# A change to a kernel

A Trainium2 kernel in Tile for eight cores. Each change is traced through the code before it is run; then its result is given, and at the end why.

## The inputs

From the reference program:

~~~python
kernel_name = 'mk_macaron_d1_jaxref_r4_5dcc6d'
~~~

The reference program's inputs, by name, type and shape, before any split over the cores:

~~~text
L0_attn_x: bfloat16 [2, 2048, 256]
L0_attn_Wq: bfloat16 [256, 256]
L0_attn_bq: bfloat16 [256]
L0_attn_Wk: bfloat16 [256, 256]
L0_attn_bk: bfloat16 [256]
L0_attn_Wv: bfloat16 [256, 256]
L0_attn_bv: bfloat16 [256]
L0_attn_Wo: bfloat16 [256, 256]
L0_attn_bo: bfloat16 [256]
L0_ffn_router_w: bfloat16 [4, 256]
L0_ffn_rn_g: bfloat16 [256]
L0_ffn_rn_b: bfloat16 [256]
L0_ffn_w1: bfloat16 [4, 256, 512]
L0_ffn_ln_g: bfloat16 [4, 512]
L0_ffn_ln_b: bfloat16 [4, 512]
L0_ffn_w2: bfloat16 [4, 512, 256]
L0_ffn_on_g: bfloat16 [256]
L0_ffn_on_b: bfloat16 [256]
~~~

## The kernel

This version passes the check below.

~~~python
import numpy as np
import ml_dtypes
from contextlib import ExitStack
import concourse.bass as bass
import concourse.tile as tile
from concourse import mybir
from concourse.libnrt import TRN2_NUM_CORES_PER_NODE, PhysicalAddress, get_dma_mask_from_physical, logical_to_physical_core_id
BF = mybir.dt.bfloat16
F32 = mybir.dt.float32
AF = mybir.ActivationFunctionType
ALU = mybir.AluOpType
AX = mybir.AxisListType
P = 128
D = 256
E = 4
HF = 512
NT = 4
EPS = 1e-5
def input_shard_spec():
    return {"L0_attn_x": ("core_a", ("core_b", "hbm"), None)}
N_ENG = 8
def _route(logical, node):
    phys = logical_to_physical_core_id(logical, node, trn_type="TRN2")
    rank = logical % 8
    root = logical_to_physical_core_id(logical - rank, node, trn_type="TRN2")
    legal = get_dma_mask_from_physical(phys, root)
    eng = [e for e in range(16) if legal >> e & 1][:N_ENG]
    assert len(eng) == N_ENG, (len(eng), phys, root)
    pa = PhysicalAddress.from_phys(root)
    return phys, (rank, pa.rid, pa.pnc, sum(1 << e for e in eng))
def _routes():
    tables = [dict(_route(lg, node) for lg in range(TRN2_NUM_CORES_PER_NODE)) for node in range(2)]
    same = tables[0] == tables[1]
    n = TRN2_NUM_CORES_PER_NODE * (1 if same else 2)
    def pick(arm):
        return tables[0 if same else arm.node_id_4 & 1][arm.pa.phys]
    return n, pick
def _consts():
    ident = np.eye(P)
    causal = (np.arange(P)[:, None] <= np.arange(P)[None, :]).astype(np.float64)
    blk = (np.arange(P)[:, None] // 16 == np.arange(P)[None, :] // 16).astype(np.float64)
    e0 = np.zeros((P, P))
    e0[0, :] = 1.0
    rt = (np.arange(P)[:, None] % 16 == np.arange(16)[None, :]).astype(np.float64)
    c = np.concatenate([ident, causal, blk, e0, rt], axis=1)
    return c.astype(ml_dtypes.bfloat16)
def _prefix_tables():
    out = np.zeros((8, P, P))
    for me in range(8):
        for r in range(8):
            if r // 4 == me // 4 and r < me:
                for n in range(16):
                    out[me, r * 16 + n, n::16] = 1.0
    return out.astype(ml_dtypes.bfloat16)
def kernel(tc, ins, outs):
    nc = tc.nc
    out = outs[0]
    x_d = ins["L0_attn_x"]
    consts_d = nc.inline_tensor(_consts(), name="consts")
    pref_d = nc.inline_tensor(_prefix_tables(), name="prefix")
    nc.scalar.preload_act_table_set("natural_log_exp_and_others")
    with ExitStack() as ctx:
        cp = ctx.enter_context(tc.tile_pool(name="cp", bufs=1))
        wk = ctx.enter_context(tc.tile_pool(name="wk", bufs=2))
        ps = ctx.enter_context(tc.tile_pool(name="ps", bufs=1, space=bass.MemoryType.PSUM))
        def bank(tag):
            return ps.tile([P, 512], F32, tag=tag, name=tag, bufs={"m": 4, "o": 2, "y": 2}[tag])
        def tbank(tag):
            return bank(tag)[:].bitcast(BF)
        pinned = [False]
        def mm(*args, **kw):
            i = nc.tensor.matmul(*args, **kw)
            if pinned[0]:
                tc.keep_in_program_order(i)
        def tr(*args, **kw):
            i = nc.tensor.transpose(*args, **kw)
            if pinned[0]:
                tc.keep_in_program_order(i)
        xb = cp.tile([P, NT, D], BF, name="xb")
        nc.sync.dma_start(out=xb[:], in_=x_d[0].rearrange("(t p) d -> p t d", p=P))
        cst = cp.tile([P, 4 * P + 16], BF, name="cst")
        nc.scalar.dma_start(out=cst[:], in_=consts_d[:, :])
        ident, causal, blk, e0 = (cst[:, i * P:(i + 1) * P] for i in range(4))
        rt = cst[:, 512:528]
        prm = cp.tile([16, P], BF, name="prm")
        nc.scalar.dma_start(out=prm[0:8], in_=ins["L0_ffn_router_w"].rearrange("e (k p) -> (e k) p", p=P))
        bt = cp.tile([P, HF], BF, name="bt")
        for e in range(E):
            nc.scalar.dma_start(out=bt[32 * e:32 * e + 1], in_=ins["L0_ffn_ln_b"][e:e + 1])
        w1 = cp.tile([P, E, 2, HF], BF, name="w1")
        for e in range(2):
            nc.sync.dma_start(out=w1[:, e], in_=ins["L0_ffn_w1"][e].rearrange("(k p) h -> p k h", p=P))
        nc.sync.dma_start(out=w1[:, 2:4].rearrange("p e k h -> p (e k) h"), in_=ins["L0_ffn_w1"][2:4].rearrange("e (k p) h -> p (e k) h", p=P))
        nc.gpsimd.dma_start(out=prm[8:10], in_=ins["L0_ffn_rn_g"].rearrange("(k p) -> k p", p=P))
        nc.gpsimd.dma_start(out=prm[10:12], in_=ins["L0_ffn_rn_b"].rearrange("(k p) -> k p", p=P))
        nc.gpsimd.dma_start(out=prm[12:14], in_=ins["L0_attn_bq"].rearrange("(k p) -> k p", p=P))
        nc.gpsimd.dma_start(out=prm[14:16], in_=ins["L0_attn_bk"].rearrange("(k p) -> k p", p=P))
        gb = cp.tile([P, E, HF], BF, name="gb")
        nc.sync.dma_start(out=gb[:].rearrange("p e h -> p (e h)"), in_=ins["L0_ffn_ln_g"].rearrange("e h -> (e h)").partition_broadcast(P))
        w2 = cp.tile([P, E, 4, D], BF, name="w2")
        nc.sync.dma_start(out=w2[:].rearrange("p e c d -> p (e c) d"), in_=ins["L0_ffn_w2"].rearrange("e (c p) d -> p (e c) d", p=P))
        ong = cp.tile([P, D], BF, name="ong")
        onb = cp.tile([P, D], BF, name="onb")
        bob = cp.tile([P, D], BF, name="bob")
        nc.sync.dma_start(out=ong[:], in_=ins["L0_ffn_on_g"][:].partition_broadcast(P))
        nc.sync.dma_start(out=onb[:], in_=ins["L0_ffn_on_b"][:].partition_broadcast(P))
        nc.sync.dma_start(out=bob[:], in_=ins["L0_attn_bo"][:].partition_broadcast(P))
        wat = cp.tile([P, 4, 2, D], BF, name="wat")
        for i, n in enumerate(("Wk", "Wv", "Wq", "Wo")):
            nc.sync.dma_start(out=wat[:, i], in_=ins["L0_attn_" + n].rearrange("(o p) d -> p o d", p=P))
        kvb = cp.tile([P, 512], BF, name="kvb")
        nc.sync.dma_start(out=kvb[:, 0:256], in_=ins["L0_attn_bk"][:].partition_broadcast(P))
        nc.sync.dma_start(out=kvb[:, 256:512], in_=ins["L0_attn_bv"][:].partition_broadcast(P))
        pid = nc.sync.partition_id()
        rw = cp.tile([P, P], BF, name="rw")
        nc.sync.dma_start(out=rw[:], in_=pref_d[bass.ds(pid, 1), :, :].rearrange("o p f -> (o p) f"))
        eps_t = cp.tile([P, 1], F32, name="eps_t")
        nc.vector.memset(eps_t[:], EPS)
        ones = cp.tile([P, 1], BF, name="ones")
        nc.vector.memset(ones[:], 1.0)
        rneg = cp.tile([P, E, P], BF, name="rneg")
        amat = cp.tile([P, E, P], BF, name="amat")
        nc.vector.memset(rneg[:], 0.0)
        for e in range(E):
            nc.vector.memset(rneg[32 * e:32 * e + 1, e], -1.0)
        stdt = cp.tile([P, 4, 2, P], BF, name="stdt")
        nc.vector.memset(stdt[:].rearrange("p a j q -> p (a j q)"), 0.0)
        onef = cp.tile([P, P], F32, name="onef")
        nc.vector.memset(onef[:], 1.0 / D)
        thr = cp.tile([P, 4, 4], F32, name="thr")
        nc.gpsimd.memset(thr[:], 0.0)
        for i in range(1, 4):
            nc.gpsimd.memset(thr[:, i, 0:i], 1e-37)
        def rsqrt(dst, src, scale=1.0):
            n = src.shape[-1]
            ln = wk.tile([P, n], F32, tag="ln%d" % n, name="ln", bufs=3)
            nc.scalar.activation(out=ln[:], in_=src, func=AF.Ln, bias=eps_t[:], scale=scale)
            nc.scalar.activation(out=dst, in_=ln[:], func=AF.Exp, scale=-0.5)
        def ln_a(src, hf):
            ts = [2 * hf, 2 * hf + 1]
            st = wk.tile([P, 2, 6], F32, tag="st", name="st")
            mv = wk.tile([P, 2, 2], F32, tag="mv", name="mv")
            r1 = wk.tile([P, 2], F32, tag="r1", name="r1")
            for j, t in enumerate(ts):
                nc.vector.bn_stats(out=st[:, j], in_=src[:, t])
                nc.vector.bn_aggr(out=mv[:, j], in_=st[:, j])
            rsqrt(r1[:], mv[:, :, 1])
            h = wk.tile([P, 2, D], BF, tag="h", name="h")
            for j, t in enumerate(ts):
                nc.vector.tensor_scalar(out=h[:, j], in0=src[:, t], scalar1=mv[:, j, 0:1], scalar2=r1[:, j:j + 1], op0=ALU.subtract, op1=ALU.mult)
            return h, mv, r1
        def ln_b(h):
            hT = wk.tile([P, 2, 256], BF, tag="hT", name="hT")
            tp = tbank("m")
            for j in range(2):
                for k in range(2):
                    tr(tp[:, k * 256 + j * P:k * 256 + (j + 1) * P], h[:, j, k * P:(k + 1) * P], ident)
            nc.scalar.copy(out=hT[:].rearrange("p a b -> p (a b)"), in_=tp[:, 0:512])
            return hT
        def ln_ratio(mv, r1):
            u = wk.tile([P, 2], F32, tag="u", name="u")
            ratio = wk.tile([P, 2], F32, tag="ratio", name="ratio")
            nc.vector.tensor_tensor(out=u[:], in0=mv[:, :, 1], in1=r1[:], op=ALU.mult)
            nc.vector.tensor_tensor(out=u[:], in0=u[:], in1=r1[:], op=ALU.mult)
            rsqrt(ratio[:], u[:])
            return ratio
        def gather(cc, hf, x3, allx, outv):
            sl = slice(2 * hf, 2 * hf + 2)
            n_arms, arms = _routes()
            for arm in tc.SwitchCoreId([mybir.EngineType.Pool, mybir.EngineType.SP], n=n_arms):
                rank, rid, pnc, mask = arms(arm)
                if rank == 0:
                    cc.wait_entry_barrier(synchronizes=[allx[:, :, sl]])
                    nc.sync.dma_start(out=outv[:, 0, sl], in_=x3[:, sl])
                    cc.wait_inc(cc.sems[hf], 7 * N_ENG, acquire=[allx[:, 1:8, sl]])
                    for t in range(2 * hf, 2 * hf + 2):
                        nc.sync.dma_start(out=outv[:, 1:8, t], in_=allx[:, 1:8, t])
                else:
                    cc.remote_dma(allx[:, rank, sl], x3[:, sl], remote_sem=cc.sems[hf], pid=pnc, routing_id=rid, dma_engine_mask=mask)
        w1c = cp.tile([P, E, 2, HF], BF, name="w1c")
        msum = cp.tile([P, E, 2], F32, name="msum")
        mneg = cp.tile([P, E, 2], F32, name="mneg")
        def centre(e):
            for k in range(2):
                if (e, k) in ((0, 0), (2, 0), (3, 0)):
                    nc.vector.tensor_reduce(out=msum[:, e, k:k + 1], in_=w1[:, e, k], axis=AX.X, op=ALU.add)
                else:
                    junk = wk.tile([P, HF], BF, tag="junk", name="junk")
                    nc.scalar.activation(out=junk[:], in_=w1[:, e, k], func=AF.Copy, accum_out=msum[:, e, k:k + 1])
            nc.vector.tensor_scalar(out=mneg[:, e], in0=msum[:, e], scalar1=-1.0 / HF, scalar2=None, op0=ALU.mult)
            for k in range(2):
                if e < 2:
                    nc.vector.tensor_scalar(out=w1c[:, e, k], in0=w1[:, e, k], scalar1=mneg[:, e, k:k + 1], scalar2=None, op0=ALU.add)
                else:
                    nc.gpsimd.tensor_scalar(out=w1c[:, e, k], in0=w1[:, e, k], scalar1=mneg[:, e, k:k + 1], scalar2=1.0, op0=ALU.add, op1=ALU.mult)
        w1g = cp.tile([P, E, 2, HF], BF, name="w1g")
        gram = cp.tile([P, E, 3, P], BF, name="gram")
        w1ts = {}
        def prep_t(e):
            w1t = wk.tile([P, 4, 2, P], BF, tag="w1t", name="w1t", bufs=3)
            w1ts[e] = w1t
            tp = tbank("y")
            for c in range(4):
                for k in range(2):
                    tr(tp[:, (c * 2 + k) * P:(c * 2 + k + 1) * P], w1c[:, e, k, c * P:(c + 1) * P], ident)
            nc.scalar.copy(out=w1t[:].rearrange("p c k f -> p (c k f)"), in_=tp[:, 0:1024])
        def prep_g(e):
            w1t = w1ts[e]
            ga = bank("m")
            for c in range(4):
                mm(ga[:, 0:256], lhsT=w1t[:, c, 1], rhs=w1t[:, c].rearrange("p k f -> p (k f)"), start=(c == 0), stop=(c == 3))
            for c in range(4):
                mm(ga[:, 256:384], lhsT=w1t[:, c, 0], rhs=w1t[:, c, 0], start=(c == 0), stop=(c == 3))
            nc.scalar.copy(out=gram[:, e, 1:3].rearrange("p a f -> p (a f)"), in_=ga[:, 128:384])
            nc.scalar.activation(out=gram[:, e, 0], in_=ga[:, 0:128], func=AF.Copy, scale=2.0)
        def prep_w(e):
            for k in range(2):
                wp = bank("m")
                if k == 0:
                    mm(wp[:], lhsT=amat[:, e], rhs=w1c[:, e, 0], start=True, stop=True)
                else:
                    mm(wp[:], lhsT=rneg[:, e], rhs=w1c[:, e, 0], start=True, stop=False)
                    mm(wp[:], lhsT=ident, rhs=w1c[:, e, 1], start=False, stop=True)
                nc.vector.tensor_tensor(out=w1g[:, e, k], in0=wp[:], in1=gb[:, e], op=ALU.mult)
            row = slice(32 * e, 32 * e + 1)
            nc.gpsimd.tensor_copy(out=w1g[row, e, 0], in_=bt[row])
        zero = cp.tile([P, 512], BF, name="zero")
        nc.vector.memset(zero[:], 0.0)
        for i in range(14):
            mm(bank("m")[:], lhsT=zero[:, 0:P], rhs=zero[:], start=True, stop=True)
        def spread(hT, eng):
            hx = wk.tile([P, E, 256], BF, tag="hx", name="hx")
            eng.tensor_copy(out=hx[:], in_=hT[:, 0:1].to_broadcast([P, E, 256]))
            return hx
        h0 = ln_a(xb, 0)
        centre(0)
        hT0 = ln_b(h0[0])
        prep_t(0)
        par = cp.tile([P, 2], F32, name="par")
        nc.vector.tensor_tensor(out=amat[:], in0=rneg[:], in1=ident.unsqueeze(1).to_broadcast([P, E, P]), op=ALU.add)
        hx0 = spread(hT0, nc.vector)
        h1 = ln_a(xb, 1)
        centre(1)
        prep_g(0)
        hT1 = ln_b(h1[0])
        hx1 = spread(hT1, nc.vector)
        centre(2)
        prep_t(1)
        centre(3)
        nc.vector.tensor_reduce(out=par[:], in_=blk.rearrange("p (g j f) -> p j g f", j=2, f=16), axis=AX.XY, op=ALU.max)
        ln1 = [(hT0, hx0, lambda: ln_ratio(h0[1], h0[2]), h0[2]), (hT1, hx1, lambda: ln_ratio(h1[1], h1[2]), h1[2])]
        cb = whl = xT = ong5 = onb5 = bqkf = bkp = None
        def params():
            nonlocal cb, whl, xT, ong5, onb5, bqkf, bkp
            prt = tbank("o")
            tr(prt[:, 0:16], prm[:], ident[0:16, 0:16])
            prf = cp.tile([P, 16], F32, name="prf")
            nc.vector.tensor_copy(out=prf[:], in_=prt[:, 0:16])
            prb = cp.tile([P, 12], BF, name="prb")
            nc.vector.tensor_copy(out=prb[:], in_=prf[:, 0:12])
            wrf = prf[:, 0:8].rearrange("p (e k) -> p k e", k=2)
            wrb = prb[:, 0:8].rearrange("p (e k) -> p k e", k=2)
            rnb = prb[:, 10:12]
            bqkf = prf[:, 12:16].rearrange("p (a k) -> p a k", k=2)
            wg = cp.tile([P, 2, E], F32, name="wg")
            for k in range(2):
                nc.vector.tensor_scalar(out=wg[:, k], in0=wrf[:, k], scalar1=prf[:, 8 + k:9 + k], scalar2=None, op0=ALU.mult)
            cb_ps = bank("o")
            for k in range(2):
                mm(cb_ps[:, 0:4], lhsT=rnb[:, k:k + 1].to_broadcast([P, P]), rhs=wrb[:, k], start=(k == 0), stop=(k == 1))
            for k in range(2):
                mm(cb_ps[:, 4:8], lhsT=onef[:], rhs=wg[:, k], start=(k == 0), stop=(k == 1))
            cb = cp.tile([P, 8], F32, name="cb")
            nc.vector.tensor_copy(out=cb[:], in_=cb_ps[:, 0:8])
            wgc = cp.tile([P, 2, E], F32, name="wgc")
            nc.vector.tensor_tensor(out=wgc[:], in0=wg[:], in1=cb[:, 4:8].unsqueeze(1).to_broadcast([P, 2, E]), op=ALU.subtract)
            whl = cp.tile([P, 2, 2, E], BF, name="whl")
            nc.vector.tensor_copy(out=whl[:, 0], in_=wgc[:])
            nc.vector.tensor_tensor(out=whl[:, 1], in0=wgc[:], in1=whl[:, 0], op=ALU.subtract)
            xT = cp.tile([P, 2, 512], BF, name="xT")
            tp = tbank("m")
            for t in range(NT):
                for k in range(2):
                    tr(tp[:, k * 512 + t * P:k * 512 + (t + 1) * P], xb[:, t, k * P:(k + 1) * P], ident)
            nc.scalar.copy(out=xT[:].rearrange("p a b -> p (a b)"), in_=tp[:, 0:1024])
            ong5 = cp.tile([P, D], F32, name="ong5")
            onb5 = cp.tile([P, D], F32, name="onb5")
            nc.gpsimd.tensor_scalar(out=ong5[:], in0=ong[:], scalar1=0.5, scalar2=0.0, op0=ALU.mult, op1=ALU.add)
            nc.gpsimd.tensor_scalar(out=onb5[:], in0=onb[:], scalar1=0.5, scalar2=0.0, op0=ALU.mult, op1=ALU.add)
            bkp = cp.tile([P, 2], F32, name="bkp")
        def ffn(get_ln, src_b5, done, first, flush=None, hooks={}):
            hx, aas, gts, lns, accs, grs, vps = {}, {}, {}, {}, {}, {}, {}
            def quad(hf, e):
                hT = lns[hf][0]
                up = bank("m")
                mm(up[:, 0:256], lhsT=gram[:, e, 2], rhs=hT[:, 0], start=True, stop=False)
                mm(up[:, 0:256], lhsT=gram[:, e, 0], rhs=hT[:, 1], start=False, stop=True)
                mm(up[:, 256:512], lhsT=gram[:, e, 1], rhs=hT[:, 1], start=True, stop=True)
                tt = wk.tile([P, 2, 256], BF, tag="tt", name="tt", bufs=4)
                nc.vector.tensor_tensor(out=tt[:].rearrange("p k f -> p (k f)"), in0=up[:], in1=hT[:].rearrange("p k f -> p (k f)"), op=ALU.mult)
                if hf not in vps:
                    vps[hf] = bank("o")
                for j in range(2):
                    for k in range(2):
                        mm(vps[hf][:, j * 4 + e:j * 4 + e + 1], lhsT=tt[:, k, j * P:(j + 1) * P], rhs=ones[:], start=(k == 0), stop=(k == 1))
            def std(hf):
                ph = hf if first else 2 + hf
                ln = wk.tile([P, 8], F32, tag="lns", name="lns")
                nc.scalar.activation(out=ln[:], in_=vps[hf][:, 0:8], func=AF.Ln, bias=eps_t[:], scale=1.0 / HF)
                nc.scalar.activation(out=stdt[:, ph].rearrange("p j (e q) -> p j e q", q=32)[:, :, :, 0], in_=ln[:].rearrange("p (j e) -> p j e", j=2), func=AF.Exp, scale=0.5)
                sp = tbank("m")
                for j in range(2):
                    tr(sp[:, j * P:(j + 1) * P], stdt[:, ph, j], ident)
                for e in range(E):
                    row = slice(32 * e, 32 * e + 1)
                    if e % 2:
                        nc.vector.tensor_copy(out=hx[hf][row, e], in_=sp[row, 0:256])
                    else:
                        nc.scalar.copy(out=hx[hf][row, e], in_=sp[row, 0:256])
                gr = wk.tile([P, 2, E], F32, tag="gr", name="gr")
                nc.scalar.activation(out=gr[:].rearrange("p j e -> p (j e)"), in_=ln[:], func=AF.Exp, scale=-0.5)
                grs[hf] = gr
            def scales(hf):
                nc.vector.tensor_tensor(out=grs[hf][:], in0=grs[hf][:], in1=gts[hf][:], op=ALU.mult)
            def w1_part(u):
                hf, e = divmod(u, 4)
                hT = lns[hf][0]
                a = wk.tile([P, 4, 256], BF, tag="a", name="a", bufs=4)
                aas[u] = a
                for b in range(2):
                    hid = bank("m")
                    for cc in range(2):
                        c = 2 * b + cc
                        mm(hid[:, cc * 256:(cc + 1) * 256], lhsT=w1g[:, e, 1, c * P:(c + 1) * P], rhs=hT[:, 1], start=True, stop=False)
                        mm(hid[:, cc * 256:(cc + 1) * 256], lhsT=w1g[:, e, 0, c * P:(c + 1) * P], rhs=hx[hf][:, e], start=False, stop=True)
                    dst = a[:, 2 * b:2 * b + 2].rearrange("p c f -> p (c f)")
                    if b == 0:
                        nc.scalar.activation(out=dst, in_=hid[:], func=AF.Relu)
                    else:
                        nc.vector.tensor_scalar(out=dst, in0=hid[:], scalar1=0.0, scalar2=None, op0=ALU.max)
            def router(hf):
                hT, _, get_ratio, r1 = lns[hf]
                ratio = get_ratio()
                lgp = bank("y")
                for j in range(2):
                    n = 0
                    for k in range(2):
                        lhs = xT[:, k, (2 * hf + j) * P:(2 * hf + j + 1) * P] if first else hT[:, k, j * P:(j + 1) * P]
                        for s in range(2):
                            mm(lgp[:, j * 4:(j + 1) * 4], lhsT=lhs, rhs=whl[:, s, k], start=(n == 0), stop=(n == 3))
                            n += 1
                if first:
                    rr = wk.tile([P, 2], F32, tag="rr", name="rr")
                    nc.vector.tensor_tensor(out=rr[:], in0=ratio[:], in1=r1[:], op=ALU.mult)
                else:
                    rr = ratio
                lg = wk.tile([P, 2, E], F32, tag="lg", name="lg")
                nc.vector.tensor_tensor(out=lg[:], in0=lgp[:, 0:8].rearrange("p (t e) -> p t e", e=4), in1=rr[:].unsqueeze(2).to_broadcast([P, 2, E]), op=ALU.mult)
                nc.vector.tensor_tensor(out=lg[:], in0=lg[:], in1=cb[:, 0:4].unsqueeze(1).to_broadcast([P, 2, E]), op=ALU.add)
                mx = wk.tile([P, 2], F32, tag="mx", name="mx")
                nc.vector.tensor_reduce(out=mx[:], in_=lg[:], axis=AX.X, op=ALU.max)
                nc.vector.tensor_tensor(out=lg[:], in0=lg[:], in1=mx[:].unsqueeze(2).to_broadcast([P, 2, E]), op=ALU.subtract)
                ex = wk.tile([P, 2, E], F32, tag="ex", name="ex")
                nc.scalar.activation(out=ex[:], in_=lg[:], func=AF.Exp)
                df = wk.tile([P, 2, 4, 4], F32, tag="df", name="df")
                for j in range(2):
                    nc.vector.tensor_tensor(out=df[:, j], in0=lg[:, j].unsqueeze(2).to_broadcast([P, 4, 4]), in1=lg[:, j].unsqueeze(1).to_broadcast([P, 4, 4]), op=ALU.subtract)
                nc.vector.tensor_tensor(out=df[:], in0=df[:], in1=thr[:].unsqueeze(1).to_broadcast([P, 2, 4, 4]), op=ALU.is_ge)
                wins = wk.tile([P, 2, E], F32, tag="wins", name="wins")
                nc.vector.tensor_reduce(out=wins[:], in_=df[:], axis=AX.X, op=ALU.add)
                zs = wk.tile([P, 2], F32, tag="zs", name="zs")
                nc.vector.tensor_reduce(out=zs[:], in_=ex[:], axis=AX.X, op=ALU.add)
                gt = wk.tile([P, 2, E], F32, tag="gt", name="gt")
                nc.vector.scalar_tensor_tensor(out=gt[:], in0=wins[:], scalar=2.5, in1=ex[:], op0=ALU.is_ge, op1=ALU.mult)
                s2 = wk.tile([P, 2], F32, tag="s2", name="s2")
                nc.vector.tensor_reduce(out=s2[:], in_=gt[:], axis=AX.X, op=ALU.add)
                nc.vector.scalar_tensor_tensor(out=s2[:], in0=zs[:], scalar=1e-8, in1=s2[:], op0=ALU.mult, op1=ALU.add)
                nc.vector.reciprocal(out=s2[:], in_=s2[:])
                nc.vector.tensor_tensor(out=gt[:], in0=gt[:], in1=s2[:].unsqueeze(2).to_broadcast([P, 2, E]), op=ALU.mult)
                gts[hf] = gt
            def w2_part(u):
                hf, e = divmod(u, 4)
                if e == 0:
                    accs[hf] = wk.tile([P, 2, D], F32, tag="acc", name="acc")
                acc, gt, a = accs[hf], grs[hf], aas[u]
                ob = bank("o")
                os_ = [ob[:, 0:256], ob[:, 256:512]]
                for j in range(2):
                    for c in range(4):
                        mm(os_[j], lhsT=a[:, c, j * P:(j + 1) * P], rhs=w2[:, e, c], start=(c == 0), stop=(c == 3))
                for j in range(2):
                    if e == 0:
                        nc.scalar.activation(out=acc[:, j], in_=os_[j], func=AF.Copy, scale=gt[:, j, e:e + 1])
                    elif e < 3 and u != 6:
                        tmp = wk.tile([P, D], F32, tag="tmp", name="tmp", bufs=4)
                        nc.scalar.activation(out=tmp[:], in_=os_[j], func=AF.Copy, scale=gt[:, j, e:e + 1])
                        nc.gpsimd.tensor_tensor(out=acc[:, j], in0=tmp[:], in1=acc[:, j], op=ALU.add)
                    else:
                        nc.vector.scalar_tensor_tensor(out=acc[:, j], in0=os_[j], scalar=gt[:, j, e:e + 1], in1=acc[:, j], op0=ALU.mult, op1=ALU.add)
                if e == 3:
                    st = wk.tile([P, 2, 6], F32, tag="st", name="st")
                    mv = wk.tile([P, 2, 2], F32, tag="mv", name="mv")
                    r1 = wk.tile([P, 2], F32, tag="r1o", name="r1o")
                    for j in range(2):
                        nc.vector.bn_stats(out=st[:, j], in_=acc[:, j])
                        nc.vector.bn_aggr(out=mv[:, j], in_=st[:, j])
                    rsqrt(r1[:], mv[:, :, 1])
                    for j in range(2):
                        nc.vector.scalar_tensor_tensor(out=acc[:, j], in0=acc[:, j], scalar=mv[:, j, 0:1], in1=ong5[:], op0=ALU.subtract, op1=ALU.mult)
                        done(2 * hf + j, acc[:, j], r1[:, j:j + 1], src_b5)
                    flush(hf)
            pinned[0] = False
            lns[0] = get_ln(0)
            hx[0] = lns[0][1]
            if first:
                lns[1] = get_ln(1)
                hx[1] = lns[1][1]
                for e in range(E):
                    quad(0, e)
                    quad(1, e)
                    if e < 3:
                        prep_g(e + 1)
                    if e < 2:
                        prep_t(e + 2)
                        prep_w(e)
                std(0)
                w1_part(0)
                std(1)
                params()
                nc.vector.tensor_scalar(out=bkp[:], in0=bqkf[:, 1], scalar1=par[:, 1:2], scalar2=None, op0=ALU.mult)
                router(0)
                scales(0)
                prep_w(2)
                w1_part(1)
                router(1)
                scales(1)
                prep_w(3)
            else:
                for e in range(3):
                    quad(0, e)
                lns[1] = get_ln(1)
                hx[1] = lns[1][1]
                quad(0, 3)
                quad(1, 0)
                std(0)
                quad(1, 1)
                w1_part(0)
                quad(1, 2)
                router(0)
                scales(0)
                quad(1, 3)
                w1_part(1)
                std(1)
                router(1)
                scales(1)
            pinned[0] = True
            for u in range(8):
                if u + 2 < 8:
                    w1_part(u + 2)
                w2_part(u)
                if u in hooks:
                    for f in hooks[u]:
                        f()
        x0b = cp.tile([P, NT, D], F32, name="x0b")
        x1 = cp.tile([P, NT, D], F32, name="x1")
        x1o = cp.tile([P, NT, D], F32, name="x1o")
        def base1():
            for t in range(NT):
                nc.gpsimd.tensor_tensor(out=x0b[:, t], in0=xb[:, t], in1=onb5[:], op=ALU.add)
        def done1(t, acc, r1, b5):
            if r1 is None:
                nc.gpsimd.tensor_tensor(out=x1[:, t], in0=acc, in1=b5[:, t], op=ALU.add)
            else:
                nc.vector.scalar_tensor_tensor(out=x1[:, t], in0=acc, scalar=r1, in1=b5[:, t], op0=ALU.mult, op1=ALU.add)
        ve = cp.tile([P, NT, 2, 8, 2, 16], BF, name="ve")
        nc.gpsimd.memset(ve[:], 0.0)
        wt = cp.tile([P, 2, 4, D], BF, name="wt")
        def attn_weights():
            for ic in range(2):
                tp = tbank("m")
                for i in range(4):
                    for oc in range(2):
                        tr(tp[:, (i * 2 + oc) * P:(i * 2 + oc + 1) * P], wat[:, i, oc, ic * P:(ic + 1) * P], ident)
                nc.scalar.copy(out=wt[:, ic].rearrange("p i d -> p (i d)"), in_=tp[:, 0:1024])
        kv = cp.tile([P, NT, 512], BF, name="kv")
        qT = cp.tile([P, 2, 512], BF, name="qT")
        kT = cp.tile([P, 2, 2, 512], BF, name="kT")
        pfx = cp.tile([P, NT + 1, 2, P], BF, name="pfx")
        mine = cp.tile([16, D], BF, name="mine")
        every = cp.tile([P, D], BF, name="every")
        yT = cp.tile([P, 2, 512], BF, name="yT")
        mp = cp.tile([P, 2, D], BF, name="mp")
        pfxT = cp.tile([P, 2, 2, P], BF, name="pfxT")
        blk2 = blk.unsqueeze(1).to_broadcast([P, 2, P])
        hTs = {}
        lna = {}
        def attn_lna(hf):
            lna[hf] = ln_a(x1, hf)[0]
        def attn_lnb(hf):
            hTs[hf] = ln_b(lna[hf])
        def attn_kv(hf):
            hT = hTs[hf]
            for j in range(2):
                t = 2 * hf + j
                pt = bank("m")
                for k in range(2):
                    mm(pt[:], lhsT=hT[:, k, j * P:(j + 1) * P], rhs=wt[:, k, 0:2].rearrange("p i d -> p (i d)"), start=(k == 0), stop=(hf == 1 and k == 1))
                if hf == 0:
                    mm(pt[:], lhsT=e0, rhs=kvb[:], start=False, stop=True)
                    nc.scalar.copy(out=kv[:, t], in_=pt[:])
                else:
                    nc.vector.tensor_tensor(out=kv[:, t], in0=pt[:], in1=kvb[:], op=ALU.add)
                vv = kv[:, t, 256:512].rearrange("p (g j f) -> p g j f", j=2, f=16)
                for jj in range(2):
                    nc.gpsimd.tensor_copy(out=ve[:, t, jj, :, jj], in_=vv[:, :, jj])
            if hf == 1:
                sp = bank("m")
                for c in range(2):
                    for t in range(NT):
                        mm(sp[:, c * P:(c + 1) * P], lhsT=kv[:, t, 256 + c * P:256 + (c + 1) * P], rhs=kv[:, t, c * P:(c + 1) * P], start=(t == 0), stop=(t == NT - 1))
                nc.vector.tensor_tensor(out=pfxT[:, 1], in0=sp[:, 0:256].rearrange("p (c f) -> p c f", c=2), in1=blk2, op=ALU.mult)
                cps = bank("m")
                mm(cps[0:16, 0:256], lhsT=rt, rhs=pfxT[:, 1].rearrange("p c f -> p (c f)"), start=True, stop=True)
                nc.vector.tensor_copy(out=mine[:], in_=cps[0:16, 0:256])
                inc = cc.remote_dma_broadcast_einops(every[:], mine[:], remote_sem=recv, repeat="R p f -> S (R p) f")
                cc.wait_inc(recv, inc, acquire=[every[:]])
        def attn_qk(hf):
            hT = hTs[hf]
            tok = slice(hf * 256, (hf + 1) * 256)
            pq = bank("m")
            pk = bank("m")
            for c in range(2):
                for k in range(2):
                    mm(pq[:, c * 256:(c + 1) * 256], lhsT=wt[:, k, 2, c * P:(c + 1) * P], rhs=hT[:, k], start=(k == 0), stop=(k == 1))
            for c in range(2):
                nc.scalar.activation(out=qT[:, c, tok], in_=pq[:, c * 256:(c + 1) * 256], func=AF.Identity, bias=bqkf[:, 0, c:c + 1], scale=1.0)
            for c in range(2):
                for k in range(2):
                    mm(pk[:, c * 256:(c + 1) * 256], lhsT=wt[:, k, 0, c * P:(c + 1) * P], rhs=hT[:, k], start=(k == 0), stop=(k == 1))
            for c in range(2):
                nc.scalar.activation(out=kT[:, c, 1, tok], in_=pk[:, c * 256:(c + 1) * 256], func=AF.Identity, bias=bkp[:, c:c + 1], scale=par[:, 1:2])
            for c in range(2):
                nc.vector.tensor_scalar(out=kT[:, c, 0, tok], in0=pk[:, c * 256:(c + 1) * 256], scalar1=bqkf[:, 1, c:c + 1], scalar2=par[:, 0:1], op0=ALU.add, op1=ALU.mult)
            for n in ((1, 2) if hf == 0 else (3,)):
                sp = bank("m")
                for c in range(2):
                    for t in range(n):
                        mm(sp[:, c * P:(c + 1) * P], lhsT=kv[:, t, c * P:(c + 1) * P], rhs=kv[:, t, 256 + c * P:256 + (c + 1) * P], start=(t == 0), stop=(t == n - 1))
                nc.vector.tensor_tensor(out=pfx[:, n], in0=sp[:, 0:256].rearrange("p (c f) -> p c f", c=2), in1=blk2, op=ALU.mult)
        ams = {}
        def attn_scores(t):
            tok = slice(t * P, (t + 1) * P)
            scs = [bank("m" if g < 2 else "oy"[t % 2]) for g in range(4)]
            for c in range(2):
                for j in range(2):
                    for g in range(4):
                        rows = slice(g * 32, (g + 1) * 32)
                        mm(scs[g][:, (c * 2 + j) * P:(c * 2 + j + 1) * P], lhsT=kT[rows, c, j, tok], rhs=qT[rows, c, tok], start=True, stop=True)
            for g in (2, 0, 3, 1):
                am = wk.tile([P, 4, P], BF, tag="am%d" % g, name="am")
                ams[t, g] = am
                if g < 2:
                    nc.vector.tensor_tensor(out=am[:], in0=scs[g][:].rearrange("p (a f) -> p a f", a=4), in1=causal.unsqueeze(1).to_broadcast([P, 4, P]), op=ALU.mult)
                else:
                    nc.scalar.copy(out=am[:].rearrange("p a f -> p (a f)"), in_=scs[g][:])
                    nc.gpsimd.affine_select(out=am[:], in_=am[:], pattern=[[0, 4], [1, P]], compare_op=ALU.is_ge, fill=0.0, base=0, channel_multiplier=-1)
        def attn_y(t):
            tok = slice(t * P, (t + 1) * P)
            yp = bank("y")
            if t:
                for c in range(2):
                    mm(yp[:, c * P:(c + 1) * P], lhsT=pfx[:, t, c], rhs=qT[:, c, tok], start=(c == 0), stop=False, skip_group_check=True)
            for c in range(2):
                for j in range(2):
                    for g in range(4):
                        rows = slice(g * 32, (g + 1) * 32)
                        mm(yp[rows, c * P:(c + 1) * P], lhsT=ve[:, t, j, c * 4 + g].rearrange("p j f -> p (j f)"), rhs=ams[t, g][:, c * 2 + j], start=(t == 0 and c == 0 and j == 0), stop=(c == 1 and j == 1), skip_group_check=True)
            nc.scalar.copy(out=yT[:, :, tok], in_=yp[:, 0:256].rearrange("p (c f) -> p c f", c=2))
        def attn_out(hf):
            pt = bank("y")
            for j in range(2):
                t = 2 * hf + j
                sl = slice(j * D, (j + 1) * D)
                for c in range(2):
                    mm(pt[:, sl], lhsT=yT[:, c, t * P:(t + 1) * P], rhs=wt[:, c, 3], start=(c == 0), stop=False)
                mm(pt[:, sl], lhsT=e0, rhs=bob[:], start=False, stop=True)
            ts = slice(2 * hf, 2 * hf + 2)
            nc.vector.tensor_tensor(out=x1o[:, ts].rearrange("p t d -> p (t d)"), in0=pt[:], in1=x1[:, ts].rearrange("p t d -> p (t d)"), op=ALU.add)
        with tc.collective(replica_groups=[list(range(8))], shared_outs=[every[:]], sems=1) as cc:
            (recv,) = cc.sems
            ffn(lambda hf: ln1[hf], x0b, done1, True, attn_lna, {0: [attn_weights, base1]})
            attn_lnb(0)
            attn_kv(0)
            attn_qk(0)
            attn_scores(0)
            attn_scores(1)
            with tc.high_priority():
                attn_lnb(1)
                attn_kv(1)
            attn_qk(1)
            attn_y(0)
            attn_y(1)
        attn_scores(2)
        attn_out(0)
        attn_scores(3)
        attn_y(2)
        attn_y(3)
        attn_out(1)
        x2 = cp.tile([P, NT, D], F32, name="x2")
        x2b = cp.tile([P, NT, D], F32, name="x2b")
        gps = bank("m")
        mm(gps[:, 0:256], lhsT=rw[:], rhs=every[:], start=True, stop=True)
        nc.vector.tensor_tensor(out=pfxT[:, 0], in0=gps[:, 0:256].rearrange("p (c f) -> p c f", c=2), in1=blk2, op=ALU.mult)
        mps = [bank("o"), bank("o")]
        for c in range(2):
            mm(mps[c][:, 0:D], lhsT=pfxT[:, 0, c], rhs=wt[:, c, 3], start=True, stop=True)
        nc.scalar.copy(out=mp[:, 0], in_=mps[0][:, 0:D])
        nc.vector.tensor_copy(out=mp[:, 1], in_=mps[1][:, 0:D])
        lnx = {}
        for hf in range(2):
            for j in range(2):
                pt = bank("m")
                t = 2 * hf + j
                for c in range(2):
                    mm(pt[:, j * D:(j + 1) * D], lhsT=qT[:, c, t * P:(t + 1) * P], rhs=mp[:, c], start=(c == 0), stop=(c == 1))
                nc.vector.tensor_tensor(out=x2[:, t], in0=pt[:, j * D:(j + 1) * D], in1=x1o[:, t], op=ALU.add)
            lnx[hf] = ln_a(x2, hf)
        def ln2(hf):
            h, mv, r1 = lnx[hf]
            hT = ln_b(h)
            return hT, spread(hT, nc.gpsimd if hf else nc.vector), lambda: ln_ratio(mv, r1), r1
        def base2():
            for t in range(NT):
                nc.gpsimd.tensor_tensor(out=x2b[:, t], in0=x2[:, t], in1=onb5[:], op=ALU.add)
        x3 = cp.tile([P, NT, D], BF, name="x3")
        def done2(t, acc, r1, b5):
            if r1 is None:
                nc.gpsimd.tensor_tensor(out=x3[:, t], in0=acc, in1=b5[:, t], op=ALU.add)
            else:
                nc.vector.scalar_tensor_tensor(out=x3[:, t], in0=acc, scalar=r1, in1=b5[:, t], op0=ALU.mult, op1=ALU.add)
        allx = cp.tile([P, 8, NT, D], BF, name="allx")
        outv = out.rearrange("b s d -> (b s) d").rearrange("(r t p) d -> p r t d", p=P, t=NT)
        with tc.collective(replica_groups=[list(range(8))], shared_outs=[allx[:]], sems=2) as cc:
            ffn(ln2, x2b, done2, False, lambda hf: gather(cc, hf, x3, allx, outv), {0: [base2]})
~~~

## The check

Each version is built for the chip and then run in the instruction-level simulator with its race detector on. The run must end, and the outputs must be finite and agree with the reference within bounds. A version can fail by a data race, a semaphore race, a deadlock, NaN or inf, wrong values, a read of memory that it has not written, or a refusal by the build. The simulator fills memory that was never written with NaN and refuses most reads of bytes that still belong to an earlier tile. Tile gives a tile its slot at its first write; tiles of one tag take their slots in the order in which the code first writes them, while other ready work may be reordered; a deadlock over slots is found when the kernel is built. The race detector takes semaphore waits and drains, with what follows from them, as order. Queue order serves between TensorE's matmuls and transposes, except in the row-tile case below; on another engine it does not order a compute instruction's write after an earlier compute instruction's read, whatever the distance. It also counts as data races, when nothing orders them, two engines on one PSUM bank and 32-partition quadrant, reads included; two matmuls from different row tiles of one tiling mode into one bank and quadrant; and two Pool instructions in which different Q7 cores both read or both write the same 16 partitions, the cores being counted from each operand's start partition. A wait on an engine's compute instruction covers its earlier compute instructions. Most reads of SBUF or PSUM bytes last written under another tensor's name are refused, padding included.

## Change 1, to the kernel above

~~~diff
--- before.py
+++ after.py
@@ -249,65 +249,81 @@
         centre(3)
         nc.vector.tensor_reduce(out=par[:], in_=blk.rearrange("p (g j f) -> p j g f", j=2, f=16), axis=AX.XY, op=ALU.max)
         ln1 = [(hT0, hx0, lambda: ln_ratio(h0[1], h0[2]), h0[2]), (hT1, hx1, lambda: ln_ratio(h1[1], h1[2]), h1[2])]
-        cb = whl = xT = ong5 = onb5 = bqkf = bkp = None
-        def params():
-            nonlocal cb, whl, xT, ong5, onb5, bqkf, bkp
-            prt = tbank("o")
-            tr(prt[:, 0:16], prm[:], ident[0:16, 0:16])
-            prf = cp.tile([P, 16], F32, name="prf")
-            nc.vector.tensor_copy(out=prf[:], in_=prt[:, 0:16])
-            prb = cp.tile([P, 12], BF, name="prb")
-            nc.vector.tensor_copy(out=prb[:], in_=prf[:, 0:12])
-            wrf = prf[:, 0:8].rearrange("p (e k) -> p k e", k=2)
-            wrb = prb[:, 0:8].rearrange("p (e k) -> p k e", k=2)
-            rnb = prb[:, 10:12]
-            bqkf = prf[:, 12:16].rearrange("p (a k) -> p a k", k=2)
-            wg = cp.tile([P, 2, E], F32, name="wg")
-            for k in range(2):
-                nc.vector.tensor_scalar(out=wg[:, k], in0=wrf[:, k], scalar1=prf[:, 8 + k:9 + k], scalar2=None, op0=ALU.mult)
-            cb_ps = bank("o")
-            for k in range(2):
-                mm(cb_ps[:, 0:4], lhsT=rnb[:, k:k + 1].to_broadcast([P, P]), rhs=wrb[:, k], start=(k == 0), stop=(k == 1))
-            for k in range(2):
-                mm(cb_ps[:, 4:8], lhsT=onef[:], rhs=wg[:, k], start=(k == 0), stop=(k == 1))
-            cb = cp.tile([P, 8], F32, name="cb")
-            nc.vector.tensor_copy(out=cb[:], in_=cb_ps[:, 0:8])
-            wgc = cp.tile([P, 2, E], F32, name="wgc")
-            nc.vector.tensor_tensor(out=wgc[:], in0=wg[:], in1=cb[:, 4:8].unsqueeze(1).to_broadcast([P, 2, E]), op=ALU.subtract)
-            whl = cp.tile([P, 2, 2, E], BF, name="whl")
-            nc.vector.tensor_copy(out=whl[:, 0], in_=wgc[:])
-            nc.vector.tensor_tensor(out=whl[:, 1], in0=wgc[:], in1=whl[:, 0], op=ALU.subtract)
-            xT = cp.tile([P, 2, 512], BF, name="xT")
-            tp = tbank("m")
+        prf = cp.tile([P, 16], F32, name="prf")
+        prb = cp.tile([P, 12], BF, name="prb")
+        wrf = prf[:, 0:8].rearrange("p (e k) -> p k e", k=2)
+        wrb = prb[:, 0:8].rearrange("p (e k) -> p k e", k=2)
+        rnb = prb[:, 10:12]
+        bqkf = prf[:, 12:16].rearrange("p (a k) -> p a k", k=2)
+        wg = cp.tile([P, 2, E], F32, name="wg")
+        cb = cp.tile([P, 8], F32, name="cb")
+        wgc = cp.tile([P, 2, E], F32, name="wgc")
+        whl = cp.tile([P, 2, 2, E], BF, name="whl")
+        bkp = cp.tile([P, 2], F32, name="bkp")
+        xT = cp.tile([P, 2, 512], BF, name="xT")
+        ong5 = cp.tile([P, D], F32, name="ong5")
+        onb5 = cp.tile([P, D], F32, name="onb5")
+        def params(i):
+            if i == 0:
+                prt = tbank("y")
+                tr(prt[:, 0:16], prm[:], ident[0:16, 0:16])
+                nc.vector.tensor_copy(out=prf[:], in_=prt[:, 0:16])
+                nc.vector.tensor_copy(out=prb[:], in_=prf[:, 0:12])
+                for k in range(2):
+                    nc.vector.tensor_scalar(out=wg[:, k], in0=wrf[:, k], scalar1=prf[:, 8 + k:9 + k], scalar2=None, op0=ALU.mult)
+                nc.vector.tensor_scalar(out=bkp[:], in0=bqkf[:, 1], scalar1=par[:, 1:2], scalar2=None, op0=ALU.mult)
+                nc.gpsimd.tensor_scalar(out=ong5[:], in0=ong[:], scalar1=0.5, scalar2=0.0, op0=ALU.mult, op1=ALU.add)
+                nc.gpsimd.tensor_scalar(out=onb5[:], in0=onb[:], scalar1=0.5, scalar2=0.0, op0=ALU.mult, op1=ALU.add)
+            if i == 1:
+                cb_ps = bank("y")
+                for k in range(2):
+                    mm(cb_ps[:, 0:4], lhsT=rnb[:, k:k + 1].to_broadcast([P, P]), rhs=wrb[:, k], start=(k == 0), stop=(k == 1))
+                for k in range(2):
+                    mm(cb_ps[:, 4:8], lhsT=onef[:], rhs=wg[:, k], start=(k == 0), stop=(k == 1))
+                nc.vector.tensor_copy(out=cb[:], in_=cb_ps[:, 0:8])
+                nc.vector.tensor_tensor(out=wgc[:], in0=wg[:], in1=cb[:, 4:8].unsqueeze(1).to_broadcast([P, 2, E]), op=ALU.subtract)
+                nc.vector.tensor_copy(out=whl[:, 0], in_=wgc[:])
+                nc.vector.tensor_tensor(out=whl[:, 1], in0=wgc[:], in1=whl[:, 0], op=ALU.subtract)
+            if i == 2:
+                tp = tbank("m")
+                for t in range(NT):
+                    for k in range(2):
+                        tr(tp[:, k * 512 + t * P:k * 512 + (t + 1) * P], xb[:, t, k * P:(k + 1) * P], ident)
+                nc.scalar.copy(out=xT[:].rearrange("p a b -> p (a b)"), in_=tp[:, 0:1024])
+        x0b = cp.tile([P, NT, D], F32, name="x0b")
+        def base1():
             for t in range(NT):
-                for k in range(2):
-                    tr(tp[:, k * 512 + t * P:k * 512 + (t + 1) * P], xb[:, t, k * P:(k + 1) * P], ident)
-            nc.scalar.copy(out=xT[:].rearrange("p a b -> p (a b)"), in_=tp[:, 0:1024])
-            ong5 = cp.tile([P, D], F32, name="ong5")
-            onb5 = cp.tile([P, D], F32, name="onb5")
-            nc.gpsimd.tensor_scalar(out=ong5[:], in0=ong[:], scalar1=0.5, scalar2=0.0, op0=ALU.mult, op1=ALU.add)
-            nc.gpsimd.tensor_scalar(out=onb5[:], in0=onb[:], scalar1=0.5, scalar2=0.0, op0=ALU.mult, op1=ALU.add)
-            bkp = cp.tile([P, 2], F32, name="bkp")
-        def ffn(get_ln, src_b5, done, first, flush=None, hooks={}):
+                nc.gpsimd.tensor_tensor(out=x0b[:, t], in0=xb[:, t], in1=onb5[:], op=ALU.add)
+        def ffn(get_ln, src_b5, done, first, flush=None, hooks=[]):
             hx, aas, gts, lns, accs, grs, vps = {}, {}, {}, {}, {}, {}, {}
-            def quad(hf, e):
+            tts = {}
+            def quad_u(hf, e):
                 hT = lns[hf][0]
                 up = bank("m")
                 mm(up[:, 0:256], lhsT=gram[:, e, 2], rhs=hT[:, 0], start=True, stop=False)
                 mm(up[:, 0:256], lhsT=gram[:, e, 0], rhs=hT[:, 1], start=False, stop=True)
                 mm(up[:, 256:512], lhsT=gram[:, e, 1], rhs=hT[:, 1], start=True, stop=True)
-                tt = wk.tile([P, 2, 256], BF, tag="tt", name="tt", bufs=4)
-                nc.vector.tensor_tensor(out=tt[:].rearrange("p k f -> p (k f)"), in0=up[:], in1=hT[:].rearrange("p k f -> p (k f)"), op=ALU.mult)
+                tts[hf, e] = wk.tile([P, 2, 256], BF, tag="tt", name="tt", bufs=4)
+                nc.vector.tensor_tensor(out=tts[hf, e][:].rearrange("p k f -> p (k f)"), in0=up[:], in1=hT[:].rearrange("p k f -> p (k f)"), op=ALU.mult)
+            def quad_o(hf, e):
                 if hf not in vps:
-                    vps[hf] = bank("o")
+                    vps[hf] = bank("y" if hf else "o")
                 for j in range(2):
                     for k in range(2):
-                        mm(vps[hf][:, j * 4 + e:j * 4 + e + 1], lhsT=tt[:, k, j * P:(j + 1) * P], rhs=ones[:], start=(k == 0), stop=(k == 1))
-            def std(hf):
+                        mm(vps[hf][:, j * 4 + e:j * 4 + e + 1], lhsT=tts[hf, e][:, k, j * P:(j + 1) * P], rhs=ones[:], start=(k == 0), stop=(k == 1))
+            def quad(hf, e):
+                quad_u(hf, e)
+                quad_o(hf, e)
+            def std_a(hf):
                 ph = hf if first else 2 + hf
                 ln = wk.tile([P, 8], F32, tag="lns", name="lns")
                 nc.scalar.activation(out=ln[:], in_=vps[hf][:, 0:8], func=AF.Ln, bias=eps_t[:], scale=1.0 / HF)
                 nc.scalar.activation(out=stdt[:, ph].rearrange("p j (e q) -> p j e q", q=32)[:, :, :, 0], in_=ln[:].rearrange("p (j e) -> p j e", j=2), func=AF.Exp, scale=0.5)
+                gr = wk.tile([P, 2, E], F32, tag="gr", name="gr")
+                nc.scalar.activation(out=gr[:].rearrange("p j e -> p (j e)"), in_=ln[:], func=AF.Exp, scale=-0.5)
+                grs[hf] = gr
+            def std_b(hf):
+                ph = hf if first else 2 + hf
                 sp = tbank("m")
                 for j in range(2):
                     tr(sp[:, j * P:(j + 1) * P], stdt[:, ph, j], ident)
@@ -317,9 +333,6 @@
                         nc.vector.tensor_copy(out=hx[hf][row, e], in_=sp[row, 0:256])
                     else:
                         nc.scalar.copy(out=hx[hf][row, e], in_=sp[row, 0:256])
-                gr = wk.tile([P, 2, E], F32, tag="gr", name="gr")
-                nc.scalar.activation(out=gr[:].rearrange("p j e -> p (j e)"), in_=ln[:], func=AF.Exp, scale=-0.5)
-                grs[hf] = gr
             def scales(hf):
                 nc.vector.tensor_tensor(out=grs[hf][:], in0=grs[hf][:], in1=gts[hf][:], op=ALU.mult)
             def w1_part(u):
@@ -417,56 +430,61 @@
                 hx[1] = lns[1][1]
                 for e in range(E):
                     quad(0, e)
-                    quad(1, e)
                     if e < 3:
                         prep_g(e + 1)
+                        params(e)
                     if e < 2:
                         prep_t(e + 2)
                         prep_w(e)
-                std(0)
-                w1_part(0)
-                std(1)
-                params()
-                nc.vector.tensor_scalar(out=bkp[:], in0=bqkf[:, 1], scalar1=par[:, 1:2], scalar2=None, op0=ALU.mult)
+                std_a(0)
+                base1()
+                prep_w(2)
+                std_b(0)
                 router(0)
                 scales(0)
-                prep_w(2)
-                w1_part(1)
+                prep_w(3)
                 router(1)
-                scales(1)
-                prep_w(3)
             else:
                 for e in range(3):
                     quad(0, e)
                 lns[1] = get_ln(1)
                 hx[1] = lns[1][1]
                 quad(0, 3)
-                quad(1, 0)
-                std(0)
-                quad(1, 1)
-                w1_part(0)
-                quad(1, 2)
+                std_a(0)
+                std_b(0)
                 router(0)
                 scales(0)
-                quad(1, 3)
-                w1_part(1)
-                std(1)
+            pinned[0] = True
+            w1_part(0)
+            quad_u(1, 0)
+            quad_u(1, 1)
+            w1_part(1)
+            quad_o(1, 0)
+            quad_o(1, 1)
+            quad_u(1, 2)
+            w2_part(0)
+            quad_u(1, 3)
+            w1_part(2)
+            quad_o(1, 2)
+            quad_o(1, 3)
+            std_a(1)
+            w2_part(1)
+            std_b(1)
+            w1_part(3)
+            if not first:
                 router(1)
-                scales(1)
-            pinned[0] = True
-            for u in range(8):
-                if u + 2 < 8:
-                    w1_part(u + 2)
+            scales(1)
+            w2_part(2)
+            w1_part(4)
+            w2_part(3)
+            for f in hooks:
+                f()
+            for u in range(4, 8):
+                if u + 1 < 8:
+                    w1_part(u + 1)
                 w2_part(u)
-                if u in hooks:
-                    for f in hooks[u]:
-                        f()
-        x0b = cp.tile([P, NT, D], F32, name="x0b")
         x1 = cp.tile([P, NT, D], F32, name="x1")
         x1o = cp.tile([P, NT, D], F32, name="x1o")
-        def base1():
-            for t in range(NT):
-                nc.gpsimd.tensor_tensor(out=x0b[:, t], in0=xb[:, t], in1=onb5[:], op=ALU.add)
         def done1(t, acc, r1, b5):
             if r1 is None:
                 nc.gpsimd.tensor_tensor(out=x1[:, t], in0=acc, in1=b5[:, t], op=ALU.add)
@@ -541,6 +559,7 @@
                 nc.scalar.activation(out=kT[:, c, 1, tok], in_=pk[:, c * 256:(c + 1) * 256], func=AF.Identity, bias=bkp[:, c:c + 1], scale=par[:, 1:2])
             for c in range(2):
                 nc.vector.tensor_scalar(out=kT[:, c, 0, tok], in0=pk[:, c * 256:(c + 1) * 256], scalar1=bqkf[:, 1, c:c + 1], scalar2=par[:, 0:1], op0=ALU.add, op1=ALU.mult)
+        def attn_state(hf):
             for n in ((1, 2) if hf == 0 else (3,)):
                 sp = bank("m")
                 for c in range(2):
@@ -588,29 +607,31 @@
             nc.vector.tensor_tensor(out=x1o[:, ts].rearrange("p t d -> p (t d)"), in0=pt[:], in1=x1[:, ts].rearrange("p t d -> p (t d)"), op=ALU.add)
         with tc.collective(replica_groups=[list(range(8))], shared_outs=[every[:]], sems=1) as cc:
             (recv,) = cc.sems
-            ffn(lambda hf: ln1[hf], x0b, done1, True, attn_lna, {0: [attn_weights, base1]})
+            ffn(lambda hf: ln1[hf], x0b, done1, True, attn_lna, [attn_weights])
             attn_lnb(0)
             attn_kv(0)
             attn_qk(0)
             attn_scores(0)
-            attn_scores(1)
             with tc.high_priority():
                 attn_lnb(1)
                 attn_kv(1)
+            attn_scores(1)
+            attn_state(0)
             attn_qk(1)
             attn_y(0)
             attn_y(1)
         attn_scores(2)
+        attn_state(1)
+        attn_scores(3)
         attn_out(0)
-        attn_scores(3)
         attn_y(2)
         attn_y(3)
-        attn_out(1)
         x2 = cp.tile([P, NT, D], F32, name="x2")
         x2b = cp.tile([P, NT, D], F32, name="x2b")
         gps = bank("m")
         mm(gps[:, 0:256], lhsT=rw[:], rhs=every[:], start=True, stop=True)
         nc.vector.tensor_tensor(out=pfxT[:, 0], in0=gps[:, 0:256].rearrange("p (c f) -> p c f", c=2), in1=blk2, op=ALU.mult)
+        attn_out(1)
         mps = [bank("o"), bank("o")]
         for c in range(2):
             mm(mps[c][:, 0:D], lhsT=pfxT[:, 0, c], rhs=wt[:, c, 3], start=True, stop=True)
@@ -641,4 +662,4 @@
         allx = cp.tile([P, 8, NT, D], BF, name="allx")
         outv = out.rearrange("b s d -> (b s) d").rearrange("(r t p) d -> p r t d", p=P, t=NT)
         with tc.collective(replica_groups=[list(range(8))], shared_outs=[allx[:]], sems=2) as cc:
-            ffn(ln2, x2b, done2, False, lambda hf: gather(cc, hf, x3, allx, outv), {0: [base2]})
+            ffn(ln2, x2b, done2, False, lambda hf: gather(cc, hf, x3, allx, outv), [base2])
~~~

### Trace

**1. The diff, in order.**
- `params` becomes `params(i)` in three parts. Its `cp` tiles move out of the function under the same names, two banks move from tag "o" to tag "y", and `bkp` is written in part 0.
- `x0b` and `base1` move above `ffn`. `hooks` becomes a list.
- `quad` splits into `quad_u` and `quad_o` with a `tts` dict. `vps[1]` moves to tag "y".
- `std` splits into `std_a` (Ln, Exp, `gr`) and `std_b` (transposes, `hx` rows).
- The `ffn` body: half 1's quads go into the pinned stretch, the loop becomes explicit, and hooks run once after `w2_part(3)`.
- `attn_state` is cut out of `attn_qk`. The attention calls are reordered and `attn_out(1)` moves after `gps`.
- The calls become `[attn_weights]` and `[base2]`.

**2. `params(i)`: is everything written before it is read?** Calls come at e = 0, 1, 2. Part 0 writes `prf`, `prb`, `wg`, `bkp`, `ong5` and `onb5`. It reads `par`, whose `tensor_reduce` stands before `ln1 =`, so that read is supplied. Part 1 reads `rnb`, `wrb` and `wg`, then writes `cb`, `wgc` and `whl`. Part 2 writes `xT`. `router(0)` comes after the loop and reads `xT`, `whl` and `cb`. The `wrf`, `wrb`, `rnb` and `bqkf` views are of the same named tiles. The closing lines are the calls `params(e)` under `if e < 3`.

**3. Tag "y" (2 slots) in the first ffn.** First writes in order: `prep_t(0)`, `prep_t(1)`, `prt`, `prep_t(2)`, `cb_ps`, `prep_t(3)`, `lgp` of router 0, `lgp` of router 1, then `vps[1]`. Each one before `vps[1]` has its only evacuation right behind it: a `scalar.copy`, a `tensor_copy` or the `tensor_tensor` into `lg`. `vps[1]` lives from `quad_o(1, 0)` to `std_a(1)`, and no other "y" tile opens in between in either ffn. In the second ffn `router(1)` takes a "y" slot after `std_a(1)`. No slot cycle arises here.

**4. Tag "o" (2 slots).** `vps[0]` is held from `quad_o(0, 0)` to `std_a(0)`. `w2_part(0)` opens an "o" bank afterwards, and each `ob` is drained by its own `w2_part`. This closes.

**5. The pinned stretch and tag "a" (4 slots).** Order: w1(0), w1(1), w2(0), w1(2), w2(1), w1(3), w2(2), w1(4), w2(3), hooks, then u = 4: w1(5), w2(4), up to u = 7: w2(7). At most three `a` tiles are live. Tag "tt" has 4 slots: `quad_u(1,0)` and `quad_u(1,1)` are consumed by `quad_o(1,0)` and `quad_o(1,1)`, and the next two by `quad_o(1,2)` and `quad_o(1,3)`. Tag "gr" has 2 slots: `grs[0]` is read to `w2_part(3)` and `grs[1]` starts in `std_a(1)`, so two suffice. `scales(1)` needs `gts[1]`: in the first ffn `router(1)` ran earlier, and in the second `if not first: router(1)` stands just above it.

**6. `hx` rows and `w1g`.** `w1_part(0)` reads `hx[0]`, whose rows come from `std_b(0)` earlier in both branches. `w1_part(4)` reads `hx[1]` after `std_b(1)`. `w1g` for e = 2 and 3 comes from `prep_w(2)` and `prep_w(3)` before the pinned part. All are supplied.

**7. Hooks in the first ffn.** Is `x0b` written before `done1` reads it? `base1()` stands after `std_a(0)`, and its operand `onb5` came from `params(0)`. `w2_part(3)` has hf, e = 0, 3 and enters `if e == 3`, calling `done(0, ...)` and `done(1, ...)` with `b5` = `x0b`. That read is served. `attn_weights` only fills `wt`, first read in `attn_kv(0)`.

**8. Hooks in the second ffn.** The same question for `x2b`. Its only writer is `base2`: `nc.gpsimd.tensor_tensor(out=x2b[:, t], in0=x2[:, t], in1=onb5[:], op=ALU.add)`. That is passed as `[base2]` and called only by `for f in hooks: f()`, which stands after `w2_part(3)`. Nothing in the `else` branch calls it; the line `base1()` is in the `if first` branch and writes another tile.

Trips: `w2_part(0)`, e = 0, makes `acc` with no use of `src_b5`. `w2_part(1)` and `w2_part(2)` add. `w2_part(3)` takes `divmod(3, 4)` = (0, 3), enters `if e == 3`, and calls `done(2 * hf + j, acc[:, j], r1[:, j:j + 1], src_b5)` for j = 0, 1. `done2` takes its second branch and reads `in1=b5[:, t]`, that is `x2b[:, 0]` and `x2b[:, 1]`, 256 fp32 each. `base2` has not been issued. In the older code `if u in hooks` with key 0 ran `base2` after `w2_part(0)`, ahead of these reads.

Can reordering rescue it? Dependencies are taken from program order, so the later `base2` write is a write-after-read against `done2` and is held behind it. `x2b` is a single `cp` tile with no earlier write, so at the read it has no bytes of its own. The last trip, `w2_part(7)`, reads `x2b[:, 2:4]` after `base2` and would be served; tokens 0 and 1 are not.

**9. Attention reorder.** `attn_state(0)` writes `pfx[:, 1]` and `pfx[:, 2]` before `attn_y(1)`, and `attn_state(1)` writes `pfx[:, 3]` before `attn_y(3)`. Tag `am` has 2 slots per g: scores 0 and 1 are consumed by `attn_y(0)` and `attn_y(1)` before scores 2 and 3. Scores 1 and 3 take two "y" banks, freed by their copies before `attn_y(0)` and `attn_out(0)`. `attn_out(1)` writes `x1o[:, 2:4]` before the `x2` loop reads it, and follows `attn_y(3)`. No fault is seen.

**10. Weighing.** One fault remains, certain on every schedule: `done2` reads `x2b[:, 0:2]` in half 0 before any instruction writes them. Nothing supplies those bytes, so the run should meet an unwritten read, or the build should refuse a tile read without a write. NaN in `x3` would be the further consequence if the read were let through. No earlier deadlock or race was found. The forecast is a read of never-written memory.

Verdict before the run: it reads memory that it has not written, or goes out of bounds (chance of passing: 3 in 100).

### Result

The version read memory that it had not written, or went out of bounds.

~~~text
concourse.bass_interp.WorkerFailure: Worker process crashed during simulation: 1 (exit code 1), 2 (exit code 1), 3 (exit code 1), 4 (exit code 1), 5 (exit code 1), 6 (exit code 1), 7 (exit code 1), 8 (exit code 1)
Worker 1 raised RuntimeError: Attempt to read data for sbuf tensor x2b_1234 (id: 169) accessed memory that's uninitialized
(The other workers' errors are in this exception's `raised`, and on stderr.)
~~~

## Trying a fix

Step 8 found it: `x2b_1234` is `x2b`, read by `done2` in `w2_part(3)` before the hooks run `base2`; all eight workers fail alike. A repair must issue `base2` before `ffn`'s half 0 ends; calling it ahead of `ffn` leaves `attn_weights` where the change put it.

~~~diff
--- before.py
+++ after.py
@@ -663,3 +663,4 @@
         outv = out.rearrange("b s d -> (b s) d").rearrange("(r t p) d -> p r t d", p=P, t=NT)
         with tc.collective(replica_groups=[list(range(8))], shared_outs=[allx[:]], sems=2) as cc:
-            ffn(ln2, x2b, done2, False, lambda hf: gather(cc, hf, x3, allx, outv), [base2])
+            base2()
+            ffn(ln2, x2b, done2, False, lambda hf: gather(cc, hf, x3, allx, outv))
~~~

All four slices of `x2b` are now written in program order before `done2` reads any. Their sources `x2` and `onb5` are complete by then, and `base2` opens no rotating tile and no bank, so slot order and space stay the same. All its operands start at partition 0, so each Q7 core keeps its own partitions. What remains is a fault in the new pinned order that the crash hid; the slot counts speak against one. Chance of passing: 87 in 100.

The patched version passed the check.

The patch cures the fault: `x2b` is filled before the second `ffn` reads it. It gives up `base2` as a hook, so its four Pool additions come earlier in program order. A call in the `else` branch of `ffn` would serve too. "All eight workers fail alike" goes beyond the message: eight exit codes are alike, but only Worker 1's error is printed. The patched version was not run on a chip.

## Why change 1 failed

The rule that decides the case comes from the check: a version can fail by a read of memory that it has not written, and `done2`'s read of `x2b` is one. Tile orders accesses by the order in the code, so a later write waits behind an earlier read and cannot supply it. Before the change, key 0 of the hooks protected these lines.

A chip would be harmed too (not run): by the code, token tiles 0 and 1 of `x3` (128 tokens each) would add leftover bytes instead of `x2` plus `onb5`.

The trace in hindsight. The forecast was right, and step 8 decided it, including the point that reordering could not move the write ahead. Its "tokens 0 and 1" should read token tiles 0 and 1, since the index `t` counts blocks of 128 tokens. On recount, step 5's bound of three live `a` tiles holds with room: program order never has more than two. The result settles the doubt left in step 10: the build accepted the version, and the simulator refused the read. Steps 2 to 7 and 9 found no second fault, and the pass of the patched version agrees, since it keeps the lines that they examined.

To carry over. When a deferred callback that is the sole writer of a buffer is moved within a hand-unrolled sequence, find the first call that reads the buffer, here the `e == 3` epilogue of half 0, and check that the callback still comes before it for every caller of the shared function.
